# A change to a kernel

A Trainium2 kernel in raw Bass. Each change is traced through the code before it is run; then its result is given, and at the end why.

## The inputs

From the reference program:

~~~python
kernel_name = 'mk_decoder_postln_d1_seqx_r4_c090d8'
~~~

The reference program's inputs, by name, type and shape:

~~~text
x: float32 [4, 512, 512]
ctx_2048: float32 [4, 64, 512]
L0_attn_Wq: float32 [512, 512]
L0_attn_Wk: float32 [512, 512]
L0_attn_Wv: float32 [512, 512]
L0_attn_Wo: float32 [512, 512]
L0_xattn_ln_w: float32 [512]
L0_xattn_ln_b: float32 [512]
L0_xattn_wq: float32 [2048, 512]
L0_xattn_wq_scale: float32 []
L0_xattn_q_in_scale: float32 [512]
L0_xattn_wqx: float32 [2048, 512]
L0_xattn_wqx_scale: float32 []
L0_xattn_qx_in_scale: float32 [512]
L0_xattn_wk: float32 [1024, 512]
L0_xattn_wk_scale: float32 []
L0_xattn_k_in_scale: float32 [512]
L0_xattn_wv: float32 [1024, 512]
L0_xattn_wv_scale: float32 []
L0_xattn_v_in_scale: float32 [512]
L0_xattn_w_kv_x: float32 [2048, 512]
L0_xattn_qln_w: float32 [128]
L0_xattn_qln_b: float32 [128]
L0_xattn_kln_w: float32 [128]
L0_xattn_kln_b: float32 [128]
L0_xattn_qxln_w: float32 [128]
L0_xattn_qxln_b: float32 [128]
L0_xattn_kxln_w: float32 [128]
L0_xattn_kxln_b: float32 [128]
L0_xattn_wproj: float32 [512, 4096]
L0_xattn_proj_w_scale: float32 []
L0_xattn_proj_in_scale: float32 []
L0_xattn_proj_smooth: float32 [4096]
L0_ffn_w_gate_up: float32 [4096, 512]
L0_ffn_w_down: float32 [512, 2048]
~~~

## The kernel

This version passes the check below. Parts that the changes do not touch are left out, as marked.

~~~python
from contextlib import ExitStack
import concourse.bass as bass
from concourse import mybir
F32 = mybir.dt.float32
F16 = mybir.dt.float16
BF16 = mybir.dt.bfloat16
U16 = mybir.dt.uint16
ALU = mybir.AluOpType
ACT = mybir.ActivationFunctionType
AX = mybir.AxisListType
RADD = bass.bass_isa.ReduceOp.add
RMAX = bass.bass_isa.ReduceOp.max
P = 128
NB = 4
S = 512
D = 512
KT = D // P
ST = S // P
NG = 8
SC = 64
F = 2048
FT = F // P
EPS = 1e-5
FP8_MAX = 448.0
FP8_TINY = 2.0 ** -6
FP8_ROUND = 1.5 * 2.0 ** 20
INT_ROUND = 1.5 * 2.0 ** 23
# ... lines 28 to 33 stand in the diff
class Chain:
    def __init__(self, eng, sem):
        self.eng, self.sem, self.base, self.n = eng, sem, 0, 0
    def do(self, ins):
        ins.then_inc(self.sem, 1)
        self.n += 1
    def sync(self):
        self.eng.wait_ge(self.sem, self.base + self.n)
    def enter(self, turn, per_turn):
        self.start, self.per_turn = self.base + self.n, per_turn
        self.base, self.n = turn * per_turn + self.start, 0
    def leave(self, turns):
        assert self.n == self.per_turn, (self.n, self.per_turn)
        self.base, self.n = self.start + turns * self.per_turn, 0
def build(nc, a, out):
    ctx = ExitStack()
    with ctx:
        def sem(name):
            return ctx.enter_context(nc.semaphore(name))
        def sb(stack, name, shape, dt=F32):
            return stack.enter_context(nc.sbuf_tensor(name, shape, dt))
        bank = [ctx.enter_context(nc.psum_tensor(f"bank{i}", [P, 512], F32)) for i in range(8)]
# ... lines 56 to 58 left out
        x1 = sb(ctx, "x1", [P, NB * ST, D])
# ... lines 60 to 65 left out
        smax = sb(ctx, "smax", [P, 4])
        smaxp = sb(ctx, "smaxp", [P, 4])
        rsmax = sb(ctx, "rsmax", [P, 4])
        hln = sb(ctx, "hln", [P, 8])
        hlk = sb(ctx, "hlk", [P, 1])
        hlq = sb(ctx, "hlq", [P, 4])
        scal = sb(ctx, "scal", [P, 6])
        gain = sb(ctx, "gain", [P, 6])
        gain2 = sb(ctx, "gain2", [P, 6])
        vgain = sb(ctx, "vgain", [P, 1])
# ... lines 76 to 81 stand in the diff
        rstd = sb(ctx, "rstd", [P, ST])
        yb0 = sb(ctx, "yb0", [P, D], BF16)
        yb = sb(ctx, "yb", [P, D], BF16)
        ymag = sb(ctx, "ymag", [P, D], BF16)
        yck = sb(ctx, "yck", [P, D], BF16)
        ysum = sb(ctx, "ysum", [P, D])
# ... lines 88 to 104 left out
        stB = ExitStack()
# ... lines 106 to 126 left out
        pxT = sb(stB, "pxT", [SC, 2, ST, P])
        bnB = sb(stB, "bnB", [P, 6, 6])
        mvB = sb(stB, "mvB", [P, 6, 2])
        pad = sb(stB, "pad", [P, 1])
        gvar = sb(stB, "gvar", [P, 2, 6])
        rdev = sb(stB, "rdev", [P, 6])
        nmx = sb(stB, "nmx", [P, ST, 2])
        su = sb(stB, "su", [P, ST, 4])
        ri = sb(stB, "ri", [P, 4])
        xmx = sb(stB, "xmx", [P, 2, ST])
# ... lines 137 to 155 stand in the diff
        hs = sb(stC, "hs", [P, 2, D])
        hh = sb(stC, "hh", [P, 2, F])
        hi_ = sb(stC, "hi_", [P, F])
# ... lines 159 to 169 stand in the diff
            wst_loaded wkx_loaded wpst_loaded
            consts_set ident_set insc_ready hlq_ready insc_max smax_ready gain_rows
            dve_own act_own pool_own
            qA_made kA_made sA_made vA_made mA_made yA_made xA_turned
            qA_out kA_out pA_exp vA_out mA_out xA_out
            maxA_ready pA_scaled yA_added varA_ready rstdA_ready xn_ready xq_ready
            scores_made proj_q_made proj_kv_made kvx_made av_made pt_made qt_made kt_made kxt_made
            xs_made pxt_made ct_made out_made
# ... lines 178 to 192 stand in the diff
        def _(sp):
            def load_xT(b, slot):
                sp.dma_start(xT[:, slot], a["xT"][b].rearrange("(k p) n -> p k n", p=P)).then_inc(xt_loaded[slot], 16)
            load_xT(0, 0)
            sp.dma_start(Wq[:], ktile(a["Wq"])).then_inc(s["w_loadedq"], 16)
            sp.dma_start(Wk[:], ktile(a["Wk"])).then_inc(s["w_loadedk"], 16)
            sp.dma_start(Wv[:], ktile(a["Wv"])).then_inc(s["w_loadedv"], 16)
            for dst, name in ((lnc[:], "lnc"), (insc[:], "insc"), (hln[:], "hln"), (scal[:], "scal"), (sm8[:], "smooth")):
                sp.dma_start(dst, a[name]).then_inc(s["small_loaded"], 16)
            sp.dma_start(Wo[:], ktile(a["Wo"])).then_inc(s["w_loadedo"], 16)
            for b in range(NB):
                sp.dma_start(x1[:, b * ST:(b + 1) * ST], a["x"][b].rearrange("(t p) n -> p t n", p=P)).then_inc(s["x_loaded"], 16)
            load_xT(1, 1)
            for b in range(2, NB):
                sp.wait_ge(s["vA_made"], ST * (b - 1))
                load_xT(b, b % 2)
            sp.wait_ge(s["gain_rows"], 1)
            sp.dma_start(scratch, rs8[:]).then_inc(s["gain_stored"], 16)
            sp.wait_ge(s["yA_made"], ST * NB)
            sp.wait_ge(s["xA_out"], KT * NB)
            sp.wait_ge(s["xq_ready"], KT * NB)
            sp.wait_ge(s["gain_stored"], 16)
            sp.dma_start(cT[:], ktile(a["ctxT"])).then_inc(s["ctx_loaded"], 16)
            def load_group(g, first, last):
                if not first:
                    sp.wait_ge(s["wl_ready"], g)
                    sp.wait_ge(s["wh_ready"], g)
                sp.dma_start(wst[:], a["wcat"][g].rearrange("(k p) n -> p k n", p=P)).then_inc(s["wst_loaded"], 16)
                if not first:
                    sp.wait_ge(s["kvx_made"], NB * g)
                sp.dma_start(wkx[:], a["wkvx"][g].rearrange("(k p) n -> p k n", p=P)).then_inc(s["wkx_loaded"], 16)
                if not first:
                    sp.wait_ge(s["wp_ready"], g)
                sp.dma_start(wpst[:], a["wproj"][g].rearrange("(k p) n -> p k n", p=P)).then_inc(s["wpst_loaded"], 16)
# ... lines 227 to 251 stand in the diff
            sp.wait_ge(s["yo_ready"], 2)
            sp.dma_start(ov[1], yo[:, 1]).then_inc(out_stored[1], 16)
            with sp.Fori(1, NB * ST // 2) as t2:
                for par in range(2):
                    sp.wait_ge(s["yo_ready"], t2 * 2 + (par + 1))
                    sp.dma_start(ov[t2 * 2 + par], yo[:, par]).then_inc(out_stored[par], 16)
            for par in range(2):
                sp.wait_ge(out_stored[par], 16 * NB * ST // 2)
        @block.tensor
        def _(pe):
# ... lines 262 to 274 left out
            def stage_a(b, slot, first):
                pe.wait_ge(xt_loaded[slot], 16 * (b // 2) + 16)
                if first:
                    pe.wait_ge(s["w_loadedq"], 16)
                for i in range(ST):
                    if not first:
                        pe.wait_ge(s["yA_added"], ST * b + (i + 1 - ST))
                    product(bank[i][:], lambda k: xT[:, slot, k, i * P:(i + 1) * P], lambda k: Wq[:, k, :]).then_inc(s["qA_made"], 1)
# ... lines 283 to 286 left out
                for i in range(ST):
                    pe.wait_ge(s["qA_out"], ST * b + i + 1)
                    product(bank[i][:], lambda k: xT[:, slot, k, i * P:(i + 1) * P], lambda k: Wk[:, k, :]).then_inc(s["kA_made"], 1)
                pe.wait_ge(s["kA_out"], ST * b + ST)
                for e in range(KT):
                    if not first:
                        pe.wait_ge(s["xA_out"], KT * b + (e + 1 - KT))
                    product(bank[4 + e][:], lambda t: qm[:, t, e * P:(e + 1) * P], lambda t: kA[:, t, :]).then_inc(s["sA_made"], 1)
                if first:
                    pe.wait_ge(s["w_loadedv"], 16)
                for f in range(KT):
                    product(bank[f][:], lambda k: Wv[:, k, f * P:(f + 1) * P], lambda k: xT[:, slot, k, :]).then_inc(s["vA_made"], 1)
# ... lines 299 to 301 left out
                for f in range(KT):
                    product(bank[4 + f][:], lambda e: pA[:, e, f * P:(f + 1) * P], lambda e: Wo[:, e, :]).then_inc(s["mA_made"], 1)
                pe.wait_ge(s["vA_out"], KT * b + KT)
                pe.wait_ge(s["mA_out"], KT * b + KT)
                for i in range(ST):
                    product(bank[i][:], lambda f: vT[:, f, i * P:(i + 1) * P], lambda f: qm[:, f, :]).then_inc(s["yA_made"], 1)
# ... lines 308 to 311 left out
            def proj(n, j, b):
                for c in (Q, QX, K, V):
                    lo, hi = WCOL[c]
                    dst = P0[:, lo:hi] if c in (Q, QX) else P1[:, lo - 512:hi - 512]
                    if c == K:
                        pe.wait_ge(s["kv_out"], 4 * n + j) if not (isinstance(n, int) and 4 * n + j == 0) else None
# ... lines 318 to 325 left out
                ins.then_inc(s["proj_kv_made"], 1)
# ... lines 327 to 384 left out
            def pair(g, b, first, last):
                n = 4 * g + b
                nxt = not (last and b == 3)
                for st in range(ST):
# ... lines 389 to 452 left out
                    if lead >= 2:
# ... lines 454 to 457 left out
                        if lead >= 3 and (st == 0 or not nxt):
                            pe.wait_ge(s["acc_done"], T - 2)
                        pe.wait_ge(s["raw_out"], 4 * n + 4 + (st + 1 if nxt and st else 0))
                        project_out(T - 2)
                    if st == 0:
# ... lines 463 to 468 left out
                        if nxt:
# ... lines 470 to 475 left out
                            if lead >= 2:
                                pe.wait_ge(s["acc_done"], T - 1)
# ... lines 478 to 486 left out
            for b in range(NB):
                pair(NG - 1, b, False, True)
            LT = 4 * TT
            pe.wait_ge(s["ct_out"], LT - 2)
            turn_c(LT - 2, 0)
            av(LT - 1, 3, (NB - 1) % 2, TT - 1)
            pe.wait_ge(s["acc_done"], LT - 2)
            project_out(LT - 2)
            turn_c(LT - 1, 1)
            pe.wait_ge(s["acc_done"], LT - 1)
# ... lines 497 to 502 stand in the diff
            def gate_up(t, par, first):
                pe.wait_ge(s["xit_out"], t + 1)
                for j in range(4):
                    for half in range(2):
                        dst = bank[(2 * j + half) % 4]
                        if j >= 2 or not first:
                            if half == 0:
                                pe.wait_ge(s["silu_done"], 4 * t + (j - 1))
                            else:
                                pe.wait_ge(s["h_made"], 4 * t + (j - 1))
                        col = half * F + j * D
# ... lines 514 to 520 stand in the diff
                        pe.wait_ge(s["ht_out"], 2 * t + (u - 1))
                    half = bank[4 + u][:, :].bitcast(BF16)
# ... lines 523 to 528 stand in the diff
                    if c % 8 == 0:
                        pe.wait_ge(s["ht_out"], 2 * t + c // 8 + 1)
                    ins = mm(bank[6][:], hT[:, c, :], wdn[:, c, :], start=(c == 0), stop=(c == FT - 1))
                ins.then_inc(s["dn_made"], 1)
# ... lines 533 to 548 stand in the diff
            two_tiles(NT - 2, False, True)
        @block.scalar
        def _(act):
            act_f = nc.scalar.activation
            def copy(dst, src):
                return act_f(dst, src, ACT.Copy)
            def x_out(b):
                for k in range(KT):
# ... lines 557 to 559 left out
                    act_f(xL[:, k, :], bank[4 + k][:], ACT.Identity, bias=lnc[:, 1, k:k + 1], scale=lnc[:, 0, k:k + 1]).then_inc(s["xA_out"], 1)
            act.wait_ge(s["small_loaded"], 16 * 5)
            for b in range(NB):
                for i in range(ST):
                    act.wait_ge(s["qA_made"], ST * b + i + 1)
                    copy(qm[:, i, :], bank[i][:]).then_inc(s["qA_out"], 1)
                if b:
                    x_out(b - 1)
                for i in range(ST):
                    act.wait_ge(s["kA_made"], ST * b + i + 1)
                    copy(kA[:, i, :], bank[i][:]).then_inc(s["kA_out"], 1)
                for e in range(KT):
                    act.wait_ge(s["maxA_ready"], KT * b + e + 1)
                    act_f(pA[:, e, :], bank[4 + e][:], ACT.Exp, bias=mxA[:, e:e + 1], scale=0.25, accum_out=suA[:, e:e + 1]).then_inc(s["pA_exp"], 1)
                for f in range(KT):
                    act.wait_ge(s["vA_made"], KT * b + f + 1)
                    copy(vT[:, f, :], bank[f][:]).then_inc(s["vA_out"], 1)
                for f in range(KT):
                    act.wait_ge(s["mA_made"], KT * b + f + 1)
                    copy(qm[:, f, :], bank[4 + f][:]).then_inc(s["mA_out"], 1)
# ... lines 580 to 593 left out
            def raw_kv(n, j, par):
# ... lines 595 to 598 left out
                act.wait_ge(s["proj_kv_made"], 4 * n + j + 1)
# ... lines 600 to 609 left out
            def kt_out(n):
                act.wait_ge(s["kt_made"], n + 1)
                act_f(kT[:, :], MB[:, :], ACT.Identity, scale=hlk[:, 0:1], bias=hln[:, 3:4]).then_inc(s["kt_out"], 1)
            def kxt_out(n):
                act.wait_ge(s["kxt_made"], n + 1)
                act_f(kxT[:, :], MB[:, 0:SC], ACT.Identity, scale=hln[:, 6:7], bias=hln[:, 7:8]).then_inc(s["kxt_out"], 1)
# ... lines 616 to 620 left out
            for j in range(4):
                raw_kv(0, j, 0)
                if j:
                    qt_out(0, j - 1)
# ... lines 625 to 630 stand in the diff
            def pair(g, b, first, last):
                n = 4 * g + b
                nxt = not (last and b == 3)
                for st in range(ST):
                    T = 4 * n + st
                    lead = 4 * b + st if first else 99
                    for h in range(2):
# ... lines 638 to 640 left out
                        act_f(pr[:, h, :], SB_[h][:], ACT.Exp, bias=nmx[:, st, h:h + 1], accum_out=su[:, st, h:h + 1]).then_inc(s["exp_done"], 1)
# ... lines 642 to 651 left out
                    for h in range(2):
# ... lines 653 to 656 left out
                        if h == 0:
                            if st == 0:
                                qt_out(n, 3)
                            elif nxt:
# ... lines 661 to 666 stand in the diff
                    if st == 0:
                        act.wait_ge(s["xs_sub"], n + 1)
                        act_f(px[:, :, :, :], px[:, :, :, :], ACT.Exp).then_inc(s["xexp_done"], 1)
                        if nxt:
# ... lines 671 to 674 left out
                    if st == 3 and b == 2 and not last:
                        act.wait_ge(s["proj_kv_made"], 4 * n + 8)
# ... lines 677 to 679 left out
            with act.Fori(1, NG - 1) as g:
                for b in range(NB):
                    pair(g, b, False, False)
            for b in range(NB):
                pair(NG - 1, b, False, True)
            LT = 4 * TT
# ... lines 686 to 732 stand in the diff
            two_tiles(NT - 2, False, True)
        @block.vector
        def _(dve):
            v = nc.vector
            own = Chain(dve, s["dve_own"])
            def fp8_round(src, rscale, dst, done=None):
                own.do(v.tensor_scalar(yb0[:], src, rscale, FP8_MAX, ALU.mult, ALU.min))
# ... lines 740 to 751 left out
                else:
                    ins.then_inc(done, 1)
# ... lines 754 to 757 left out
            v.tensor_reduce(smaxp[:], insc[:], AX.X, ALU.max).then_inc(s["insc_max"], 1)
# ... lines 759 to 774 left out
            v.tensor_tensor(hlk[:], hln[:, 2:3], gain[:, 4:5], ALU.mult).then_inc(s["hlq_ready"], 1)
            v.tensor_scalar(rs8[:, 0:256], rs8[:, 0:256], vgain[0:NG, :], None, ALU.mult).then_inc(s["gain_rows"], 1)
# ... lines 777 to 782 left out
            def ln_rows(src, dst, done, each, rows):
# ... lines 784 to 791 left out
                for t in range(ST):
                    ins = v.tensor_scalar(dst(t), src(t), mv[:, t, 0:1], rstd[:, t:t + 1], ALU.subtract, ALU.mult)
                    if each:
                        ins.then_inc(done, 1)
# ... lines 796 to 798 left out
            for b in range(NB):
# ... lines 800 to 802 left out
                for e in range(KT):
# ... lines 804 to 806 left out
                    v.tensor_scalar(mxA[:, e:e + 1], riA[:, e:e + 1], -0.25, None, ALU.mult).then_inc(s["maxA_ready"], 1)
# ... lines 808 to 857 left out
            def attention_rows(T, st, later=True):
# ... lines 859 to 872 left out
                v.tensor_scalar(yck[:], ymag[:], FP8_TINY, FP8_ROUND, ALU.max, ALU.mult).then_inc(s["yck_ready"], 1)
            def accumulate(T, slot):
                dve.wait_ge(s["out_made"], T + 1)
                v.scalar_tensor_tensor(out=x1[:, slot, :], in0=P0[:, :], scalar=pscale[:, 0:1], in1=x1[:, slot, :],
                                       op0=ALU.mult, op1=ALU.add).then_inc(s["acc_done"], 1)
# ... lines 878 to 890 left out
            def pair(g, b, first, last):
                n = 4 * g + b
                nxt = not (last and b == 3)
                for st in range(ST):
# ... lines 895 to 898 left out
                    for h in range(2):
                        dve.wait_ge(s["scores_made"], 2 * T + h + 1)
                        v.tensor_reduce(nmx[:, st, h:h + 1], SB_[h][:], AX.X, ALU.max, negate=True).then_inc(s["max_ready"], 1)
# ... lines 902 to 914 left out
                    if st == 0:
# ... lines 916 to 919 left out
                        v.tensor_tensor(px[:].rearrange("p h t s -> p (h t) s"), MB[:, :].rearrange("p (u s) -> p u s", s=SC),
                                        xmx[:].rearrange("p h t -> p (h t)").unsqueeze(2).to_broadcast([P, 2 * ST, SC]),
                                        ALU.subtract).then_inc(s["xs_sub"], 1)
# ... lines 923 to 927 left out
                        v.tensor_reduce(su[:, :, 2:4].rearrange("p t h -> p h t"), px[:, :, :, :], AX.X, ALU.add).then_inc(s["xs_sum"], 1)
                        dve.wait_ge(s["xs_sum"], n + 1)
                    if st == 3 and b == 2 and not last:
                        dve.wait_ge(s["proj_kv_made"], 4 * n + 8)
# ... lines 932 to 934 left out
            with dve.Fori(1, NG - 1) as g:
                own.enter(g - 1, PER_GROUP)
                for b in range(NB):
                    pair(g, b, False, False)
            own.leave(NG - 2)
# ... lines 940 to 1037 stand in the diff
            own = Chain(pool, s["pool_own"])
            for m in (identf, identb):
                own.do(g.memset(m[:], 0.0))
            own.sync()
            for m in (identf, identb):
                g.affine_select(out=m[:], in_=m[:], compare_op=ALU.not_equal, fill=1.0, base=0, pattern=[[-1, P]],
# ... lines 1044 to 1051 stand in the diff
            for i in range(2 * NB):
                pool.wait_ge(s["varA_ready"], i + 1)
                own.do(g.tensor_tensor(vE[:], mv[:, :, 1], cst[:, 2, 0:ST], ALU.add))
                own.sync()
                g.tensor_tensor(rstd[:], vE[:], cst[:, 4, 0:ST], ALU.pow).then_inc(s["rstdA_ready"], 1)
            def deviations(tile):
                pool.wait_ge(s["bn_ready"], tile + 1)
                own.do(g.tensor_tensor(gvar[:, 0, :], mvB[:, :, 1], gain2[:], ALU.mult))
# ... lines 1060 to 1062 left out
                g.tensor_tensor(rdev[:], gvar[:, 1, :], CPOW, ALU.pow).then_inc(s["stats_ready"], 1)
            def round_rows(T, st):
# ... lines 1065 to 1067 left out
                g.tensor_tensor(cq[:, st % 2, :], ysum[:], yck[:], ALU.subtract).then_inc(s["cq_ready"], 1)
            def pair(gr, b, first, last):
                n = 4 * gr + b
                nxt = not (last and b == 3)
                for st in range(ST):
                    T = 4 * n + st
                    if nxt and st == 3:
                        deviations(4 * n + 4 + 3)
                    if not (first and b == 0 and st == 0):
# ... lines 1077 to 1082 stand in the diff
                pair(0, b, True, False)
            with pool.Fori(1, NG - 1) as gr:
                own.enter(gr - 1, POOL_GROUP)
                for b in range(NB):
                    pair(gr, b, False, False)
            own.leave(NG - 2)
            for b in range(NB):
                pair(NG - 1, b, False, True)
# ... lines 1091 to 1117 stand in the diff
        return np.ascontiguousarray(np.asarray(x).reshape(KT, P).T)
    wq, wqx, wk, wv = (np.asarray(i[f"L0_xattn_{n}"]) for n in ("wq", "wqx", "wk", "wv"))
    wkv = np.asarray(i["L0_xattn_w_kv_x"])
    wproj = np.asarray(i["L0_xattn_wproj"]).T
    smooth = np.asarray(i["L0_xattn_proj_smooth"])
    half = NG * 256
# ... lines 1124 to 1154 left out
~~~

## The check

Each version is built for the chip and then run in the instruction-level simulator with its race detector on. The run must end, and the outputs must be finite and agree with the reference within bounds. A version can fail by a data race, a semaphore race, a deadlock, NaN or inf, wrong values, a read of memory that it has not written, or a refusal by the build. The simulator fills memory that was never written with NaN and refuses most reads of bytes that still belong to an earlier tile. The race detector takes semaphore waits and drains, with what follows from them, as order. Queue order serves between TensorE's matmuls and transposes, except in the row-tile case below; on another engine it does not order a compute instruction's write after an earlier compute instruction's read, whatever the distance. It also counts as data races, when nothing orders them, two engines on one PSUM bank and 32-partition quadrant, reads included; two matmuls from different row tiles of one tiling mode into one bank and quadrant; and two Pool instructions in which different Q7 cores both read or both write the same 16 partitions, the cores being counted from each operand's start partition. A wait on an engine's compute instruction covers its earlier compute instructions. Most reads of SBUF or PSUM bytes last written under another tensor's name are refused, padding included.

## Change 1, to the kernel above

~~~diff
--- before.py
+++ after.py
@@ -28,6 +28,8 @@
 Q, QX, K, V = range(4)
 WCOL = {Q: (0, 256), QX: (256, 512), K: (512, 640), V: (640, 768)}
 NW = 768
+W1, W2 = 2 * F * D // (P * NB * NG), F * D // (P * NB * NG)
+NCH = 8
 PER_GROUP = 68
 POOL_GROUP = 48
 PER_TWO = 22
@@ -76,6 +78,12 @@
         pscale = sb(ctx, "pscale", [P, 1])
         cst = sb(ctx, "cst", [P, 6, 8])
         CEPS, CPOW = cst[:, 2, 0:6], cst[:, 4, 0:6]
+        asum = sb(ctx, "asum", [P, NB, 2])
+        asum1 = sb(ctx, "asum1", [P, NB, 2])
+        asum2 = sb(ctx, "asum2", [P, 2])
+        asum3 = sb(ctx, "asum3", [P, 2])
+        wsc = sb(ctx, "wsc", [P, 2])
+        winv = sb(ctx, "winv", [P, 2])
         mv = sb(ctx, "mv", [P, ST, 2])
         bnA = sb(ctx, "bnA", [P, ST, 6])
         vE = sb(ctx, "vE", [P, ST])
@@ -137,19 +145,14 @@
         on = sb(stB, "on", [P, D])
         cq = sb(stB, "cq", [P, 2, D], BF16)
         cqT = sb(stB, "cqT", [P, 4, P], BF16)
+        wa = sb(stB, "wa", [P, (W1 + W2)])
         stB.close()
         stageAB.close()
         stC = ExitStack()
+        wch = sb(stC, "wch", [P, NCH, F])
         wgu = sb(stC, "wgu", [P, KT, 2 * F], BF16)
         wdn = sb(stC, "wdn", [P, FT, D], BF16)
-        wch = sb(stC, "wch", [P, 2, F])
-        tch = sb(stC, "tch", [P, F], BF16)
-        asum = sb(stC, "asum", [P, 12])
-        asum2 = sb(stC, "asum2", [P, 2])
-        asum3 = sb(stC, "asum3", [P, 2])
-        wsc = sb(stC, "wsc", [P, 2])
-        wth = sb(stC, "wth", [P, 2, 2])
-        x2 = sb(stC, "x2", [P, D])
+        y = sb(stC, "y", [P, D])
         xi = sb(stC, "xi", [P, D])
         xib = sb(stC, "xib", [P, D], BF16)
         xiT = sb(stC, "xiT", [P, 2, KT, P], BF16)
@@ -159,11 +162,13 @@
         hb = sb(stC, "hb", [P, F], BF16)
         hT = sb(stC, "hT", [P, FT, P], BF16)
         yo = sb(stC, "yo", [P, 2, D])
-        am = sb(stC, "am", [P, 2, 4])
+        am = sb(stC, "am", [P, 2, 2])
         am2 = sb(stC, "am2", [P, 2, 4])
-        bnC = sb(stC, "bnC", [P, 6])
-        mvC = sb(stC, "mvC", [P, 2])
-        rsC = sb(stC, "rsC", [P, 8])
+        bnC = sb(stC, "bnC", [P, 2, 6])
+        mvC = sb(stC, "mvC", [P, 2, 2])
+        vC = sb(stC, "vC", [P, 2])
+        rsC = sb(stC, "rsC", [P, 2])
+        padC = sb(stC, "padC", [P, 1])
         stC.close()
         scratch = nc.dram_tensor("smooth_gain", (NG, D), F32, kind="Internal").ap()
         names = """small_loaded x_loaded w_loadedq w_loadedk w_loadedv w_loadedo ctx_loaded gain_stored gain_loaded
@@ -178,15 +183,19 @@
             max_ready exp_done raw_out kv_out kvx_out qt_out kt_out kxt_out ct_out pt_out pxt_out xexp_done
             bn_ready stats_ready nq_ready xs_sub xs_sum norm_done yck_ready cq_ready acc_done
             wh_ready wl_ready wp_ready rsm_ready
-            abs_ready absum_ready wsc_ready thr_done tern_made chunk_abs
-            xi_made xit_made xit_out gu_made silu_done h_made hr_added hb_ready ht_made ht_out dn_made y_ready
-            varC_ready rstdC_ready yo_ready""".split()
+            abs_loaded abs_made abs_added abs_ready absum_ready tern_scaled tern_int tern_made
+            xi_added xi_made xit_made xit_out gu_made silu_done h_made hr_added hb_ready ht_made ht_out dn_made y_ready
+            varX_ready varY_ready rstdX_ready rstdY_ready yo_ready""".split()
         s = {n: sem(n) for n in names}
-        chunk_loaded = [sem(f"chunk_loaded{i}") for i in range(2)]
+        chunk_loaded = [sem(f"chunk_loaded{i}") for i in range(NCH)]
         out_stored = [sem(f"out_stored{i}") for i in range(2)]
         xt_loaded = [sem(f"xt_loaded{i}") for i in range(2)]
         block = ctx.enter_context(nc.Block())
         TT = NB * NG
+        def tern(c):
+            if c < 8:
+                return wgu[:, c // 2, (c % 2) * F:(c % 2 + 1) * F]
+            return wdn[:, (c - 8) * 4:(c - 7) * 4, :].rearrange("p k n -> p (k n)")
         def ktile(ap):
             return ap.rearrange("(k p) n -> p k n", p=P)
         @block.sync
@@ -227,25 +236,32 @@
                 if not first:
                     sp.wait_ge(s["rsm_ready"], g)
                 sp.dma_start(rsmn[:], scratch[g].partition_broadcast(P)).then_inc(s["gain_loaded"], 16)
+            abs1 = a["wgu"].rearrange("(n r) (c w) -> n (r c) w", n=TT, w=W1)
+            abs2 = a["wdn"].rearrange("(n r) (c w) -> n (r c) w", n=TT, w=W2)
+            def load_abs(n, first=False):
+                if not first:
+                    sp.wait_ge(s["abs_made"], n)
+                sp.dma_start(wa[:, 0:W1], abs1[n]).then_inc(s["abs_loaded"], 16)
+                sp.dma_start(wa[:, W1:W1 + W2], abs2[n]).then_inc(s["abs_loaded"], 16)
             load_group(0, True, False)
+            for n in range(3):
+                load_abs(n, n == 0)
             with sp.Fori(1, NG) as g:
                 load_group(g, False, False)
-            sp.wait_ge(s["acc_done"], 4 * TT)
-            n = 0
-            for turn in range(2):
-                for c in range(12):
-                    if n >= 14:
-                        sp.wait_ge(s["tern_made"], n - 13)
-                    elif n >= 2:
-                        sp.wait_ge(s["chunk_abs"], n - 1)
-                    dst = wch[:, n % 2, :]
-                    if c < 8:
-                        src = ktile(a["wgu"])[:, c // 2, (c % 2) * F:(c % 2 + 1) * F]
-                    else:
-                        src = ktile(a["wdn"])[:, (c - 8) * 4:(c - 7) * 4, :]
-                        dst = dst.rearrange("p (k n) -> p k n", k=4)
-                    sp.dma_start(dst, src).then_inc(chunk_loaded[n % 2], 16)
-                    n += 1
+                for b in range(NB):
+                    load_abs(g * NB + (b - 1))
+            load_abs(TT - 1)
+            sp.wait_ge(s["proj_kv_made"], 4 * TT)
+            for c in range(12):
+                if c >= NCH:
+                    sp.wait_ge(s["tern_int"], c - NCH + 1)
+                dst = wch[:, c % NCH, :]
+                if c < 8:
+                    src = ktile(a["wgu"])[:, c // 2, (c % 2) * F:(c % 2 + 1) * F]
+                else:
+                    src = ktile(a["wdn"])[:, (c - 8) * 4:(c - 7) * 4, :]
+                    dst = dst.rearrange("p (k n) -> p k n", k=4)
+                sp.dma_start(dst, src).then_inc(chunk_loaded[c % NCH], 16)
             ov = out.rearrange("b (t p) n -> (b t) p n", p=P)
             sp.wait_ge(s["yo_ready"], 1)
             sp.dma_start(ov[0], yo[:, 0]).then_inc(out_stored[0], 16)
@@ -497,6 +513,8 @@
             project_out(LT - 1)
             def turn_x(t, par):
                 pe.wait_ge(s["xi_made"], t + 1)
+                if par or not (isinstance(t, int) and t == 0):
+                    pe.wait_ge(s["xit_out"], t)
                 for k in range(KT):
                     ins = nc.tensor.transpose(MBh[:, k * P:(k + 1) * P], xib[:, k * P:(k + 1) * P], identb[:])
                 ins.then_inc(s["xit_made"], 1)
@@ -514,7 +532,7 @@
                         for k in range(KT):
                             ins = mm(dst[:], xiT[:, par, k, :], wgu[:, k, col:col + D], start=(k == 0), stop=(k == KT - 1))
                         ins.then_inc(s["gu_made"], 1)
-            def down(t, first):
+            def down(t, first, x_par):
                 for u in range(2):
                     pe.wait_ge(s["hb_ready"], 4 * t + 2 * u + 2)
                     if not first:
@@ -523,6 +541,8 @@
                     for c in range(8):
                         ins = nc.tensor.transpose(half[:, c * P:(c + 1) * P], hb[:, (8 * u + c) * P:(8 * u + c + 1) * P], identb[:])
                     ins.then_inc(s["ht_made"], 1)
+                if x_par is not None:
+                    turn_x(t + 2, x_par)
                 if not first:
                     pe.wait_ge(s["y_ready"], t)
                 for c in range(FT):
@@ -533,16 +553,16 @@
             NT = NB * ST
             pe.wait_ge(s["acc_done"], LT)
             turn_x(0, 0)
+            turn_x(1, 1)
+            pe.wait_ge(s["tern_made"], 8)
+            gate_up(0, 0, True)
             pe.wait_ge(s["tern_made"], 12)
-            gate_up(0, 0, True)
             def two_tiles(t0, first, last):
                 for par in range(2):
                     t = t0 + par
-                    f = first and par == 0
                     if not (last and par == 1):
-                        turn_x(t + 1, 1 - par)
                         gate_up(t + 1, 1 - par, False)
-                    down(t, f)
+                    down(t, first and par == 0, None if last else par)
             two_tiles(0, True, False)
             with pe.Fori(1, NT // 2 - 1) as t2:
                 two_tiles(t2 * 2, False, False)
@@ -625,6 +645,12 @@
             kt_out(0)
             kxt_out(0)
             rows_proj(0)
+            def sum_abs(g, b, n, first):
+                act.wait_ge(s["abs_loaded"], 32 * n + 32)
+                if b == 0 and not first:
+                    act.wait_ge(s["abs_added"], g)
+                act_f(wa[:, 0:W1], wa[:, 0:W1], ACT.Abs, accum_out=asum[:, b, 0:1])
+                act_f(wa[:, W1:W1 + W2], wa[:, W1:W1 + W2], ACT.Abs, accum_out=asum[:, b, 1:2]).then_inc(s["abs_made"], 1)
             def ct_out(T):
                 act.wait_ge(s["ct_made"], T + 1)
                 copy(cqT[:, :, :], MBh[:, 0:512].rearrange("p (c s) -> p c s", c=4)).then_inc(s["ct_out"], 1)
@@ -661,6 +687,8 @@
                                 qt_out(n + 1, st - 1)
                             if st == 3 and nxt:
                                 kt_out(n + 1)
+                    if st == 2:
+                        sum_abs(g, b, n, first)
                     if b == 0 and st == 1 and not first:
                         act.wait_ge(s["out_made"], T - 1)
                         rows_proj(g)
@@ -686,47 +714,54 @@
             ct_out(LT - 2)
             ct_out(LT - 1)
             NT = NB * ST
-            for c in range(12):
-                act.wait_ge(chunk_loaded[c % 2], 16 * (c // 2 + 1))
-                if c:
-                    act.wait_ge(s["chunk_abs"], c)
-                act_f(tch[:, :], wch[:, c % 2, :], ACT.Abs, accum_out=asum[:, c:c + 1]).then_inc(s["chunk_abs"], 1)
-            def xt_out(t, par, first):
+            def xt_out(t, par):
                 act.wait_ge(s["xit_made"], t + 1)
-                if not first:
-                    act.wait_ge(s["gu_made"], 8 * t - 8)
                 copy(xiT[:, par, :, :], MBh[:, 0:512].rearrange("p (c s) -> p c s", c=4)).then_inc(s["xit_out"], 1)
-            def silu(t, par):
-                for j in range(4):
-                    act.wait_ge(s["gu_made"], 8 * t + 2 * j + 1)
-                    if par is not None:
-                        pass
-                    act.wait_ge(s["h_made"], 4 * t + (j - 1)) if not (isinstance(t, int) and 4 * t + j < 2) else None
-                    act_f(hs[:, j % 2, :], bank[(2 * j) % 4][:], ACT.Silu, scale=am2[:, par, 0:1]).then_inc(s["silu_done"], 1)
+            def xi_out(t, par):
+                act.wait_ge(s["xi_added"], t + 1)
+                if par or not (isinstance(t, int) and t == 0):
+                    act.wait_ge(s["xit_made"], t)
+                act_f(xib[:], xi[:], ACT.Copy, bias=-INT_ROUND).then_inc(s["xi_made"], 1)
+            def silu(t, par, j, first=False):
+                act.wait_ge(s["gu_made"], 8 * t + 2 * j + 1)
+                if not (first and j < 2):
+                    act.wait_ge(s["h_made"], 4 * t + (j - 1))
+                act_f(hs[:, j % 2, :], bank[(2 * j) % 4][:], ACT.Silu, scale=am2[:, par, 0:1]).then_inc(s["silu_done"], 1)
+            def hb_out(t, j, first):
+                act.wait_ge(s["hr_added"], 4 * t + j + 1)
+                if j == 0 and not first:
+                    act.wait_ge(s["ht_made"], 2 * t)
+                act_f(hb[:, j * D:(j + 1) * D], hi_[:, j * D:(j + 1) * D], ACT.Copy, bias=-INT_ROUND).then_inc(s["hb_ready"], 1)
             def h_out(t, first):
                 for u in range(2):
                     act.wait_ge(s["ht_made"], 2 * t + u + 1)
                     if u == 0 and not first:
                         act.wait_ge(s["dn_made"], t)
                     copy(hT[:, 8 * u:8 * u + 8, :], bank[4 + u][:, :].bitcast(BF16).rearrange("p (c s) -> p c s", c=8)).then_inc(s["ht_out"], 1)
-            def hb_round(t, first):
-                for j in range(4):
-                    act.wait_ge(s["hr_added"], 4 * t + j + 1)
-                    if j == 0 and not first:
-                        act.wait_ge(s["ht_made"], 2 * t)
-                    act_f(hb[:, j * D:(j + 1) * D], hi_[:, j * D:(j + 1) * D], ACT.Copy, bias=-INT_ROUND).then_inc(s["hb_ready"], 1)
-            xt_out(0, 0, True)
-            silu(0, 0)
+            for c in range(12):
+                act.wait_ge(s["tern_scaled"], c + 1)
+                act_f(tern(c), wch[:, c % NCH, :], ACT.Copy, bias=-INT_ROUND).then_inc(s["tern_int"], 1)
+                if c in (2, 6):
+                    xi_out(c // 4, c // 4)
+                if c in (3, 7):
+                    xt_out(c // 4, c // 4)
+            for j in range(4):
+                silu(0, 0, j, True)
             def two_tiles(t0, first, last):
                 for par in range(2):
                     t = t0 + par
                     f = first and par == 0
-                    if not (last and par == 1):
-                        xt_out(t + 1, 1 - par, f)
-                    hb_round(t, f)
-                    if not (last and par == 1):
-                        silu(t + 1, 1 - par)
+                    more = not (last and par == 1)
+                    for j in range(4):
+                        hb_out(t, j, f)
+                    for j in range(4):
+                        if more:
+                            silu(t + 1, 1 - par, j)
+                        if j == 2 and not last:
+                            xi_out(t + 2, par)
                     h_out(t, f)
+                    if not last:
+                        xt_out(t + 2, par)
             two_tiles(0, True, False)
             with act.Fori(1, NT // 2 - 1) as t2:
                 two_tiles(t2 * 2, False, False)
@@ -940,98 +975,125 @@
             for b in range(NB):
                 pair(NG - 1, b, False, True)
             LT = 4 * TT
+            dve.wait_ge(s["abs_added"], NG)
+            v.tensor_reduce(asum2[:], asum1[:].rearrange("p b w -> p w b"), AX.X, ALU.add).then_inc(s["abs_ready"], 1)
             accumulate(LT - 3, 13)
             attention_rows(LT - 1, 3)
             accumulate(LT - 2, 14)
+            dve.wait_ge(s["absum_ready"], 1)
+            own.do(v.tensor_scalar(wsc[:, 0:1], asum3[:, 0:1], 1.0 / (2 * F * D), EPS, ALU.mult, ALU.max))
+            own.do(v.tensor_scalar(wsc[:, 1:2], asum3[:, 1:2], 1.0 / (F * D), EPS, ALU.mult, ALU.max))
+            own.sync()
+            own.do(v.reciprocal(winv[:], wsc[:]))
+            own.sync()
             accumulate(LT - 1, 15)
             dve.wait_ge(s["acc_done"], LT)
             dve.wait_ge(s["ct_out"], LT)
             NT = NB * ST
-            dve.wait_ge(s["chunk_abs"], 12)
-            own.do(v.tensor_reduce(asum2[:, 0:1], asum[:, 0:8], AX.X, ALU.add))
-            v.tensor_reduce(asum2[:, 1:2], asum[:, 8:12], AX.X, ALU.add).then_inc(s["abs_ready"], 1)
-            dve.wait_ge(s["absum_ready"], 1)
-            own.do(v.tensor_scalar(wsc[:, 0:1], asum3[:, 0:1], 1.0 / (2 * F * D), EPS, ALU.mult, ALU.max))
-            own.do(v.tensor_scalar(wsc[:, 1:2], asum3[:, 1:2], 1.0 / (F * D), EPS, ALU.mult, ALU.max))
-            own.sync()
-            own.do(v.tensor_scalar(wth[:, 0, :], wsc[:], -0.5, None, ALU.mult))
-            own.do(v.tensor_scalar(wth[:, 1, :], wsc[:], 0.5, None, ALU.mult))
-            own.sync()
-            for c in range(12):
-                w = 0 if c < 8 else 1
-                dve.wait_ge(chunk_loaded[c % 2], 16 * (c // 2 + 7))
-                own.do(v.tensor_scalar(tch[:], wch[:, c % 2, :], wth[:, 1, w:w + 1], None, ALU.is_gt))
-                own.sync()
-                dst = wgu[:, c // 2, (c % 2) * F:(c % 2 + 1) * F] if c < 8 else wdn[:, (c - 8) * 4:(c - 7) * 4, :].rearrange("p k n -> p (k n)")
-                v.scalar_tensor_tensor(out=dst, in0=wch[:, c % 2, :], scalar=wth[:, 0, w:w + 1], in1=tch[:],
-                                       op0=ALU.is_lt, op1=ALU.subtract).then_inc(s["tern_made"], 1)
-                dve.wait_ge(s["tern_made"], c + 1)
-            def scales(dst_inv, dst_back, w, src, between=lambda: None):
-                own.do(v.tensor_reduce(am[:, 0, 0:1], src, AX.X, ALU.max, apply_absolute_value=True))
-                between()
-                own.sync()
-                own.do(v.tensor_scalar(am[:, 0, 1:2], am[:, 0, 0:1], EPS, 1.0 / 127.0, ALU.max, ALU.mult))
-                own.sync()
-                own.do(v.reciprocal(dst_inv, am[:, 0, 1:2]))
-                own.do(v.tensor_scalar(dst_back, am[:, 0, 1:2], wsc[:, w:w + 1], -1.0, ALU.mult, ALU.mult))
-                own.sync()
-            def layernorm_row(src, dst, done, count):
-                v.bn_stats(bnC[:], src).then_inc(s["varC_ready"], 1)
-                dve.wait_ge(s["rstdC_ready"], count)
-                ins = v.tensor_scalar(dst, src, mvC[:, 0:1], rsC[:, 0:1], ALU.subtract, ALU.mult)
-                if done is None:
-                    own.do(ins)
-                    own.sync()
-                else:
-                    ins.then_inc(done, 1)
-            def x_prepare(t, par, first):
-                layernorm_row(x1[:, t, :], x2[:], None, 1 if first else 2 * t)
-                scales(am2[:, par, 2:3], am2[:, par, 0:1], 0, x2[:], lambda: own.do(v.tensor_copy(x1[:, t, :], x2[:])))
-                own.do(v.tensor_scalar(xi[:], x2[:], am2[:, par, 2:3], INT_ROUND, ALU.mult, ALU.add))
-                own.sync()
+            def stats(src, slot, done):
+                own.do(v.bn_stats(bnC[:, slot, :], src))
+                own.sync()
+                v.memset(padC[:], 0.0)
+                v.bn_aggr(mvC[:, slot, :], bnC[:, slot, :]).then_inc(done, 1)
+            def scales(par, w, wait=None):
+                own.do(v.tensor_scalar(am[:, w, 1:2], am[:, w, 0:1], EPS, 1.0 / 127.0, ALU.max, ALU.mult))
+                own.sync()
+                own.do(v.reciprocal(am2[:, par, 2 + w:3 + w], am[:, w, 1:2]))
+                own.do(v.tensor_scalar(am2[:, par, w:w + 1], am[:, w, 1:2], wsc[:, w:w + 1], None, ALU.mult))
+                own.sync()
+            def x_stats(t):
+                stats(x1[:, t, :], 0, s["varX_ready"])
+            def x_prepare(t, par):
+                dve.wait_ge(s["rstdX_ready"], t + 1)
+                own.do(v.tensor_scalar(x1[:, t, :], x1[:, t, :], mvC[:, 0, 0:1], rsC[:, 0:1], ALU.subtract, ALU.mult))
+                own.sync()
+                v.memset(padC[:], 0.0)
+                own.do(v.tensor_reduce(am[:, 0, 0:1], x1[:, t, :], AX.X, ALU.max, apply_absolute_value=True))
+                own.sync()
+                scales(par, 0)
+                if par or not (isinstance(t, int) and t == 0):
+                    dve.wait_ge(s["xi_made"], t)
+                v.tensor_scalar(xi[:], x1[:, t, :], am2[:, par, 2:3], INT_ROUND, ALU.mult, ALU.add).then_inc(s["xi_added"], 1)
+            def h_make(t, par, j):
+                dve.wait_ge(s["gu_made"], 8 * t + 2 * j + 2)
+                dve.wait_ge(s["silu_done"], 4 * t + j + 1)
+                v.scalar_tensor_tensor(out=hh[:, par, j * D:(j + 1) * D], in0=bank[(2 * j + 1) % 4][:], scalar=am2[:, par, 0:1],
+                                       in1=hs[:, j % 2, :], op0=ALU.mult, op1=ALU.mult).then_inc(s["h_made"], 1)
+            def h_scales(t, par):
+                dve.wait_ge(s["h_made"], 4 * t + 4)
+                own.do(v.tensor_reduce(am[:, 1, 0:1], hh[:, par, :], AX.X, ALU.max, apply_absolute_value=True))
+                own.sync()
+                scales(par, 1)
+            def h_round(t, par, j, first):
                 if not first:
-                    dve.wait_ge(s["xit_made"], t)
-                v.tensor_scalar(xib[:], xi[:], INT_ROUND, None, ALU.subtract).then_inc(s["xi_made"], 1)
-            def h_make(t, par):
-                for j in range(4):
-                    dve.wait_ge(s["gu_made"], 8 * t + 2 * j + 2)
-                    dve.wait_ge(s["silu_done"], 4 * t + j + 1)
-                    v.scalar_tensor_tensor(out=hh[:, par, j * D:(j + 1) * D], in0=bank[(2 * j + 1) % 4][:], scalar=am2[:, par, 0:1],
-                                           in1=hs[:, j % 2, :], op0=ALU.mult, op1=ALU.mult).then_inc(s["h_made"], 1)
-            def h_round(t, par, first):
-                dve.wait_ge(s["h_made"], 4 * t + 4)
-                scales(am2[:, par, 3:4], am2[:, par, 1:2], 1, hh[:, par, :])
-                for j in range(4):
-                    if not first:
-                        dve.wait_ge(s["hb_ready"], 4 * t + (j - 3))
-                    v.tensor_scalar(hi_[:, j * D:(j + 1) * D], hh[:, par, j * D:(j + 1) * D], am2[:, par, 3:4], INT_ROUND,
-                                    ALU.mult, ALU.add).then_inc(s["hr_added"], 1)
-            def finish(t, par, turn, first, count):
+                    dve.wait_ge(s["hb_ready"], 4 * t + (j - 3))
+                v.tensor_scalar(hi_[:, j * D:(j + 1) * D], hh[:, par, j * D:(j + 1) * D], am2[:, par, 3:4], INT_ROUND,
+                                ALU.mult, ALU.add).then_inc(s["hr_added"], 1)
+            def y_make(t, par):
                 dve.wait_ge(s["dn_made"], t + 1)
-                v.scalar_tensor_tensor(out=xi[:], in0=bank[6][:], scalar=am2[:, par, 1:2], in1=x1[:, t, :],
+                v.scalar_tensor_tensor(out=y[:], in0=bank[6][:], scalar=am2[:, par, 1:2], in1=x1[:, t, :],
                                        op0=ALU.mult, op1=ALU.add).then_inc(s["y_ready"], 1)
                 dve.wait_ge(s["y_ready"], t + 1)
-                if not first:
-                    dve.wait_ge(out_stored[par], turn * 16)
-                layernorm_row(xi[:], yo[:, par], s["yo_ready"], count)
-            x_prepare(0, 0, True)
-            h_make(0, 0)
+                stats(y[:], 1, s["varY_ready"])
+            def y_out(t, par, stores):
+                dve.wait_ge(s["rstdY_ready"], t + 1)
+                if stores is not None:
+                    dve.wait_ge(out_stored[par], 16 * stores)
+                v.tensor_scalar(yo[:, par], y[:], mvC[:, 1, 0:1], rsC[:, 1:2], ALU.subtract, ALU.mult).then_inc(s["yo_ready"], 1)
+            def tern_scale(c):
+                w = 0 if c < 8 else 1
+                dve.wait_ge(chunk_loaded[c % NCH], 16 * (c // NCH + 1))
+                v.tensor_scalar(wch[:, c % NCH, :], wch[:, c % NCH, :], winv[:, w:w + 1], INT_ROUND, ALU.mult, ALU.add).then_inc(s["tern_scaled"], 1)
+            def tern_clip(c):
+                dve.wait_ge(s["tern_int"], c + 1)
+                v.tensor_scalar(tern(c), tern(c), 1.0, -1.0, ALU.min, ALU.max).then_inc(s["tern_made"], 1)
+            x_stats(0)
+            tern_scale(0)
+            tern_scale(1)
+            x_prepare(0, 0)
+            x_stats(1)
+            for c in range(2, 12):
+                tern_scale(c)
+                tern_clip(c - 2)
+                if c == 4:
+                    x_prepare(1, 1)
+                    x_stats(2)
+            for j in range(4):
+                if j in (0, 2):
+                    tern_clip(10 + j // 2)
+                h_make(0, 0, j)
             def two_tiles(turn, first, last):
                 for par in range(2):
                     t = turn * 2 + par
-                    f = first and par == 0
-                    if not (last and par == 1):
-                        x_prepare(t + 1, 1 - par, False)
-                    h_round(t, par, f)
-                    if not (last and par == 1):
-                        h_make(t + 1, 1 - par)
-                    finish(t, par, turn, first, 2 * NT if last and par == 1 else 2 * t + 3)
+                    f = turn == 0 if isinstance(turn, int) else False
+                    f = f and par == 0
+                    more = not (last and par == 1)
+                    h_scales(t, par)
+                    for j in range(4):
+                        h_round(t, par, j, f)
+                    if not f:
+                        y_make(t - 1, 1 - par)
+                    for j in range(4):
+                        if more:
+                            h_make(t + 1, 1 - par, j)
+                        if j == 1 and not last:
+                            x_prepare(t + 2, par)
+                    if not f:
+                        stores = turn + (par - 1)
+                        y_out(t - 1, 1 - par, None if isinstance(turn, int) and stores == 0 else stores)
+                    if not last and not (isinstance(t, int) and t + 3 >= NT):
+                        x_stats(t + 3)
             two_tiles(0, True, False)
-            with dve.Fori(1, NT // 2 - 1) as t2:
-                own.enter(t2 - 1, PER_TWO)
+            two_tiles(1, True, False)
+            with dve.Fori(2, NT // 2 - 2) as t2:
+                own.enter(t2 - 2, PER_TWO)
                 two_tiles(t2, False, False)
-            own.leave(NT // 2 - 2)
+            own.leave(NT // 2 - 4)
+            two_tiles(NT // 2 - 2, False, False)
             two_tiles(NT // 2 - 1, False, True)
+            dve.wait_ge(s["yo_ready"], NT - 1)
+            y_make(NT - 1, 1)
+            y_out(NT - 1, 1, NT // 2 - 1)
         @block.gpsimd
         def _(pool):
             g = nc.gpsimd
@@ -1044,8 +1106,7 @@
                                 channel_multiplier=1).then_inc(s["ident_set"], 1)
             for i, c in enumerate((32.0, 1.0 / P, EPS, 0.5, -0.5)):
                 own.do(g.memset(cst[:, i, :], c))
-            own.do(g.memset(cst[:, 5, 0:1], D / 4.0))
-            own.do(g.memset(cst[:, 5, 1:2], 1.0 / D))
+            own.do(g.memset(asum1[:], 0.0))
             own.sync()
             pool.wait_ge(s["insc_max"], 1)
             g.partition_all_reduce(smax[:], smaxp[:], P, RMAX).then_inc(s["smax_ready"], 1)
@@ -1077,6 +1138,9 @@
                         round_rows(T - 1, (st - 1) % 4)
                     if nxt and st < 3:
                         deviations(4 * n + 4 + st)
+                    if b == 3 and st == 3:
+                        pool.wait_ge(s["abs_made"], 4 * gr + 4)
+                        g.tensor_tensor(asum1[:], asum1[:], asum[:], ALU.add).then_inc(s["abs_added"], 1)
             for j in range(4):
                 deviations(j)
             for b in range(NB):
@@ -1091,27 +1155,25 @@
             round_rows(4 * TT - 1, 3)
             pool.wait_ge(s["abs_ready"], 1)
             g.partition_all_reduce(asum3[:], asum2[:], P, RADD).then_inc(s["absum_ready"], 1)
-            with pool.Fori(1, 2 * NB * ST + 1) as i:
-                own.enter(i - 1, 8)
-                pool.wait_ge(s["varC_ready"], i)
-                tmp = [rsC[:, k:k + 1] for k in range(1, 8)]
-                own.do(g.tensor_tensor(tmp[0], bnC[:, 1:2], bnC[:, 4:5], ALU.subtract))
-                own.do(g.tensor_tensor(tmp[1], bnC[:, 2:3], bnC[:, 5:6], ALU.add))
-                own.do(g.tensor_tensor(tmp[2], bnC[:, 1:2], bnC[:, 4:5], ALU.add))
-                own.sync()
-                own.do(g.tensor_tensor(tmp[3], tmp[0], tmp[0], ALU.mult))
-                own.sync()
-                own.do(g.tensor_tensor(tmp[4], tmp[3], cst[:, 5, 0:1], ALU.mult))
-                own.sync()
-                own.do(g.tensor_tensor(tmp[5], tmp[4], tmp[1], ALU.add))
-                own.sync()
-                own.do(g.tensor_tensor(tmp[6], tmp[5], cst[:, 5, 1:2], ALU.mult))
-                own.sync()
-                own.do(g.tensor_tensor(tmp[4], tmp[6], cst[:, 2, 0:1], ALU.add))
-                own.sync()
-                g.tensor_tensor(mvC[:, 0:1], tmp[2], cst[:, 3, 0:1], ALU.mult)
-                g.tensor_tensor(rsC[:, 0:1], tmp[4], cst[:, 4, 0:1], ALU.pow).then_inc(s["rstdC_ready"], 1)
-            own.leave(2 * NB * ST)
+            def deviation(slot, var, count, done):
+                pool.wait_ge(var, count)
+                own.do(g.tensor_tensor(vC[:, slot:slot + 1], mvC[:, slot, 1:2], cst[:, 2, 0:1], ALU.add))
+                own.sync()
+                g.tensor_tensor(rsC[:, slot:slot + 1], vC[:, slot:slot + 1], cst[:, 4, 0:1], ALU.pow).then_inc(done, 1)
+            def of_x(t):
+                deviation(0, s["varX_ready"], t + 1, s["rstdX_ready"])
+            def of_y(t):
+                deviation(1, s["varY_ready"], t + 1, s["rstdY_ready"])
+            NT = NB * ST
+            for t in range(4):
+                of_x(t)
+            with pool.Fori(0, NT - 4) as t:
+                own.enter(t, 2)
+                of_y(t)
+                of_x(t + 4)
+            own.leave(NT - 4)
+            for t in range(NT - 4, NT):
+                of_y(t)
 def layout(i):
     import numpy as np
     def cols(x):
~~~

### Trace

1. The diff in order:
   - Constants W1 = 2·2048·512/(128·32) = 512, W2 = 256, NCH = 8.
   - `asum`, `asum1`, `asum2`, `asum3`, `wsc`, `winv` become long-lived. `wa` joins stB. `wch` grows to 8 slots at the head of stC. `tch`, `wth`, `x2` go, and `y`, `vC`, `padC` come.
   - New semaphores, and eight `chunk_loaded`.
   - SP gains `load_abs`, and the chunk load now waits on `proj_kv_made`.
   - PE moves `turn_x` into `down`.
   - ACT gains `sum_abs`, the ternary conversion and `xi_out`.
   - DVE has a new software pipeline.
   - Pool gains the `asum1` add and `deviation`.

2. Shapes of the weight slices. `abs1` is wgu [512, 4096] with n = 32, so r = 16, c = 8, and (r c) = 128 rows of 512. Strides 4096 and 512 merge, since 8·512 = 4096. `abs2` is wdn [2048, 512], so r = 64, c = 2, w = 256, again 128 rows. The slices of 32 turns cover each matrix once. `asum1` adds [P,4,2] over eight groups, and the reduce over b, with Pool's `partition_all_reduce`, gives the whole sum. The scale 1/(2·F·D) matches.

3. Do the `load_abs` counts meet? SP loads n = 0, 1, 2, then for g = 1..7 loads 4g−1..4g+2 (3..30), then 31. Turn n adds 32, and ACT waits `32 * n + 32`, the full total of both DMAs. The next load waits `abs_made` ≥ n, so the increments cannot mix. `wa` is overwritten only after the second `act_f` of the turn, whose increment covers the first.

4. Can SP stall the kernel? `load_group(g)` now follows `abs_made` ≥ 4g−2, made at pair (g−1, 1), st 2. ACT at pair (g−1, 3), st 2 then needs load 4g−1, which sits behind every wait of `load_group(g)`. `rows_proj(g)` runs at b = 0, st 1 of group g, and the printed ACT and DVE blocks on `proj_kv_made` sit at b = 2, st 3, after the two early turns. The lines raising `kvx_made`, `wp_ready` and `rsm_ready` are left out. Nothing printed makes one depend on pair (g−1, 3) being past st 2.

5. `asum` reuse. Pool waits `abs_made` 4gr+4, adds, and raises `abs_added`. ACT at b = 0 waits `abs_added` ≥ g before overwriting. Pool's next read of `asum1` comes after later `own.sync` calls, and a wait on a compute instruction covers earlier compute instructions of that engine. The memset is synced.

6. End of stage B. DVE waits `abs_added` 8. Pool's add at pair (7, 3), st 3 follows `round_rows(LT-2)`, which does not need `attention_rows(LT-1)`. Pool then runs `round_rows(LT-1)`, which DVE feeds before it waits on `absum_ready`. `accumulate(LT-3)` and `(LT-2)` release PE as before. No cycle appears.

7. When is `wch` written? It takes 8·2048·4 = 64 KiB from the start of stC, and SP waits only `proj_kv_made` ≥ 128, reached before pair 31 has finished. Whatever lies in those bytes must be dead by then. The declarations of stageAB and the head of stB are left out, so this stays unsettled. Slots of `wgu` and `wdn` are written later: ACT waits `tern_scaled`, and DVE waits `acc_done` LT and `ct_out` LT first.

8. Space. stC holds wch 64, wgu 32, wdn 16, y 2, xi 2, xib 1, xiT 2, hs 4, hh 16, hi_ 8, hb 4, hT 4, yo 4 = 159 KiB plus small ones. With x1 at 32 KiB and the y rows at 6 KiB this is 197 KiB. The Trainium skill's page on SBUF puts the usable size near 208 KiB. Several long-lived names are left out, so the total cannot be formed.

9. Ternary pipeline. DVE scales 0 and 1, then for c = 2..11 scales c and clips c−2 after `tern_int` c−1. Chunk 8 reuses slot 0 after `tern_int` ≥ 1, and `chunk_loaded[0]` is awaited at 32. ACT runs `xi_out(0)` at c = 2 and `xt_out(0)` at c = 3. DVE's `x_prepare(1)` at c = 4 needs `xi_made` 1, already in reach. `xi_out(1)` at c = 6 and `xt_out(1)` at c = 7 are fed by `turn_x(1,1)`, which needs `xit_out` 1. PE waits `tern_made` 8 for the gate and 12 before `two_tiles`; clips 10 and 11 fall beside `h_make` j = 0 and 2. The sign also agrees: the old negated ternary had a −1 in the back scale, and both are gone. `ACT.Copy` with bias −INT_ROUND gives small integers, exact in BF16.

10. Chain counts. A steady tile has h_scales 4, `y_make` 1, `x_prepare` 5 and `x_stats` 1, which is 11. Two make 22 = PER_TWO. The DVE loop runs turns 2..5, and `leave(4)` agrees. Pool's loop has 2 per turn over 12 turns, entered at t = 0.

11. Pool order against DVE. Pool runs `of_x` 0..3, then `of_y(t)`, `of_x(t+4)`. DVE tile 1 runs `y_make(0)`, `x_prepare(3)`, `y_out(0)`, `x_stats(4)`. `of_x(3)` was fed at the end of tile 0. Tile 2 needs `of_y(1)` after `of_x(4)`, fed in tile 1. At t = 13, t+3 = 16 is skipped, and Pool closes with `of_y` 12..15.

12. Main loop, middle trip t = 4. PE runs `gate_up(5)`, transposes for 4, `turn_x(6)`, down. ACT runs `hb_out(4)`, `silu(5)` with `xi_out(6)` after j = 2, `h_out(4)`, `xt_out(6)`. DVE runs `x_prepare(6)` after `h_make(5, 1)`, which needs only silu 0 and 1. No circle forms. Is xiT[0] still read when `xt_out(6)` writes it? The removed `gu_made` wait is covered by `silu(5, 3)`, which waited `gu_made` 47, past `gate_up(4)`.

13. Write after read on DVE. `y_make(t-1)` writes `y` after `y_out(t-2)` read it; the `own.sync` calls in `h_scales(t)` cover that, and the last one has `yo_ready` 15. mvC and rsC slots are rewritten only after `x_prepare` or `y_out`, followed by a sync. am2[par, 0] is rewritten for t+2 after silu(t) was awaited. `hi_` waits `hb_ready` 4t+j−3, and `xi` waits `xi_made`.

14. `yo` reuse. Turn 1, par 1 stores tile 2 into slot 0 and waits `out_stored[0]` 16. Turn t2, par 0 stores tile 2·t2−1 and waits 16·(t2−1). The final tile waits 16·7. All match the earlier stores.

15. PSUM. Gates use banks 0–3, transposes 4 and 5, down 6. `MBh` is now read by ACT while down runs, so it must be another bank; its definition is left out, and bank 7 is the one unused. `turn_x` waits `xit_out` t before rewriting it.

16. Forecast: no printed line yields a failure. The riskiest new access is the early DMA into `wch`, guarded by `sp.wait_ge(s["proj_kv_made"], 4 * TT)`, with the layout beneath it out of sight. Next are SP's order around `load_group` and the space total. The counts elsewhere all close, so a pass is the likelier result, with a data race on `wch` as the main alternative.

Verdict before the run: it passes the check (chance of passing: 70 in 100).

### Result

The version passed the check.

## Why change 1 passed

A near version failed with a data race:

~~~text
RaceCondition: Single-core race (core 0)
WRITE(y) without proper synchronization with prior op READ(y) which is DVE instruction #4887, but this WRITE is only synchronized with DVE instructions through #4886.
Prior Instruction I-12328 : DVE TensorScalarPtr wait:S[out_stored0]>=112 out=[dt.float32@yo_set:[[1024, 128], [1, 512]]] in=[dt.float32@y_set:[[512, 128], [1, 512]], dt.float32@mvC_set+2:[[4, 128], [1, 1]], dt.float32@rsC_set+1:[[2, 128], [1, 1]]] op0=AluOpType.subtract reverse0=False op1=AluOpType.mult reverse1=False apply_transpose=False is_tensor_scalar_addr=False is_scalar_tensor_tensor=False is_tensor_tensor_scan=False negate_second_output=False  update:S[yo_ready]++1
[cut]
~~~

From that version to this one (the hunks that bear on the fault; 12 others are left out):

~~~diff
--- before.py
+++ after.py
@@ -1092,4 +1092,5 @@
             two_tiles(NT // 2 - 2, False, False)
             two_tiles(NT // 2 - 1, False, True)
+            dve.wait_ge(s["yo_ready"], NT - 1)
             y_make(NT - 1, 1)
             y_out(NT - 1, 1, NT // 2 - 1)
~~~

The weakest place is the single buffer `y` at the end of the DVE stream. `y_out(14)` reads `y`, and the next instruction, `y_make(15)`, overwrites it. In earlier tiles `h_scales(t)` stands between such a pair, and its `own.sync()` waits on instructions issued after the read. After tile 15's loop body nothing of that kind follows: `x_stats` is skipped, and `y_make` itself waits only on `dn_made`. The line that orders the pair is `dve.wait_ge(s["yo_ready"], NT - 1)`: `y_out` increments `yo_ready`, so 15 means that tile 14's read is complete.

The near version lacks that line. Its message names a `READ(y)` with `wait:S[out_stored0]>=112`. Since 112 = 16·7, this is `y_out(14)` writing slot 0 in turn 7, par 1. It is DVE instruction #4887, while the write is ordered only through #4886. The message prints only `WRITE(y)`; the write is `y_make(15)`, since only `y_make` writes `y` and no other call of it follows `y_out(14)`. The deciding rule comes from the check and the message: off TensorE, queue order does not order a compute instruction's write after an earlier compute instruction's read. What a chip does without the wait was not run.

The trace in hindsight. The forecast was right. Step 13 decided it: the `own.sync` calls in `h_scales(t)` order the earlier tiles' pairs, and `yo_ready` 15 orders the last. One statement is false. Step 9 has `turn_x(1,1)` feed both `xi_out(1)` and `xt_out(1)`. It feeds only `xt_out(1)`: `xi_out(1)` waits `xi_added` 2 and `xit_made` 1, and it feeds `turn_x(1,1)`, which waits `xi_made` 2. The order still closes. Step 4's "two early turns" holds for the two that SP awaits before `load_group(g)`; a third, at b = 2, st 2, also precedes b = 2, st 3. Steps 4, 7, 8 and 15 rested partly on left-out lines (the lines raising what `load_group` waits for, the bytes under `wch`, the space total, the bank of `MBh`). The pass settles these for the build and the simulator. Step 16 ranked `wch` as riskiest; no run shows a fault there, while the near run shows one at `y`.

To carry over. When a software pipeline drains a single buffer on VectorE, check the last read and the write after it separately: the wait that ordered them in the loop body may have no copy in the tail.
